# A change to a kernel

A Trainium2 kernel in Tile for eight cores. Each change is traced through the code before it is run; then its result is given, and at the end why.

## The inputs

From the reference program:

~~~python
kernel_name = 'mk_adaln_d1_jaxref_r2_014875'
~~~

The reference program's inputs, by name, type and shape, before any split over the cores:

~~~text
L0_attn_x: bfloat16 [8, 1024, 512]
L0_attn_ln_w: bfloat16 [2, 512]
L0_attn_ln_b: bfloat16 [2, 512]
L0_attn_in_proj_w: bfloat16 [2, 2192, 512]
L0_attn_conv_w: bfloat16 [2, 1152, 4]
L0_attn_conv_b: bfloat16 [2, 1152]
L0_attn_dt_bias: bfloat16 [2, 16]
L0_attn_A_log: bfloat16 [2, 16]
L0_attn_D: bfloat16 [2, 16]
L0_attn_rms_w: bfloat16 [2, 1024]
L0_attn_out_proj_w: bfloat16 [2, 512, 1024]
L0_ffn_W_r: bfloat16 [512, 512]
L0_ffn_W_k: bfloat16 [512, 512]
L0_ffn_W_v: bfloat16 [512, 512]
L0_ffn_mu_r: bfloat16 [512]
L0_ffn_mu_k: bfloat16 [512]
L0_c: bfloat16 [8, 512]
L0_wmod: bfloat16 [512, 3072]
~~~

## The kernel

This version passes the check below.

~~~python
import concourse.bass as bass
import concourse.tile as tile
from concourse import mybir
from concourse.masks import make_identity, make_upper_triangular
from concourse.kernels.custom_comms.mesh import tile_mesh_allgather_device
F32 = mybir.dt.float32
I32 = mybir.dt.int32
BF = mybir.dt.bfloat16
ACT = mybir.ActivationFunctionType
OP = mybir.AluOpType
D = 512
DI = 1024
NH = 16
HD = 64
DP = 2192
L = 1024
L_CH = L // 128
EPS = 1e-5
LN2 = 0.6931471805599453
GROUPS = [list(range(8))]
def input_shard_spec():
    b = ("core_a", "core_b", "hbm")
    return {"L0_attn_x": (b, None, None), "L0_c": (b, None)}
def kernel(tc, ins, outs):
    nc = tc.nc
    out = outs[0]
    x_in = ins["L0_attn_x"]
    v, s, g, t = nc.vector, nc.scalar, nc.gpsimd, nc.tensor
    with (
        tc.sbuf_pool(name="const", bufs=1) as const,
        tc.sbuf_pool(name="work", bufs=2) as work,
        tc.sbuf_pool(name="small", bufs=2) as small,
        tc.psum_pool(name="psum", bufs=2) as psum,
        tc.tile_pool(name="dram", bufs=3, space=bass.MemoryType.DRAM) as dram,
    ):
        PS_BUFS = {"p0": 2, "p1": 2, "h0": 1, "h1": 1, "f": 2}
        def P(tag, shape=(128, 512), dt=F32):
            return psum.tile(list(shape), dt, name=f"ps_{tag}", bufs=PS_BUFS[tag])
        def W(name, shape, dt=BF, bufs=2):
            return work.tile(list(shape), dt, name=name, bufs=bufs)
        def G2(l, shape, dt=BF):
            return work.tile(list(shape), dt, name=f"g2_{l}", bufs=5)
        def TH(l):
            return work.tile([128, 512], BF, name=f"th{l}", bufs=2)
        cr4 = W("sz0", [4, 128])
        nc.sync.dma_start(out=cr4[:], in_=ins["L0_c"][:, :].rearrange("o (k p) -> (o k) p", p=128))
        wm_view = ins["L0_wmod"][:, :].rearrange("(k p) n -> p k n", p=128)
        def load_wmod(i):
            res = []
            for q in range(2):
                w = G2(1, [128, 2, 512])
                nc.sync.dma_start(out=w[:], in_=wm_view[:, 2 * q:2 * q + 2, i * 512:(i + 1) * 512])
                res += [w[:, 0, :], w[:, 1, :]]
            return res
        def load_x(c, name="xt"):
            xt = W(name, [128, D])
            nc.sync.dma_start(out=xt[:], in_=x_in[0, c * 128:(c + 1) * 128, :])
            return xt
        wm_pre = {1: load_wmod(1)}
        x_pre = {0: load_x(0)}
        wm_pre[0] = load_wmod(0)
        winT, woT = [], []
        for l in range(2):
            winT.append(const.tile([128, 4, DP], BF, name=f"winT{l}"))
            woT.append(const.tile([128, 8, D], BF, name=f"woT{l}"))
        wf = {n: const.tile([128, 4, D], BF, name=f"w{n}T") for n in "rkv"}
        vrow = W("sz1", [40, 128], bufs=1)
        rows = ((0, ins["L0_attn_ln_w"][:, :].rearrange("l (k p) -> (l k) p", p=128)),
                (8, ins["L0_attn_ln_b"][:, :].rearrange("l (k p) -> (l k) p", p=128)),
                (16, ins["L0_attn_rms_w"][:, :].rearrange("l (k p) -> (l k) p", p=128)),
                (32, ins["L0_ffn_mu_r"][:].rearrange("(k p) -> k p", p=128)),
                (36, ins["L0_ffn_mu_k"][:].rearrange("(k p) -> k p", p=128)))
        for r0, ap in rows:
            nc.scalar.dma_start(out=vrow[r0:r0 + ap.shape[0]], in_=ap)
        rb = const.tile([128, 3, 2, NH], BF, name="rb")
        for i, n in enumerate(("dt_bias", "A_log", "D")):
            nc.gpsimd.dma_start(out=rb[:, i], in_=ins[f"L0_attn_{n}"][:, :].unsqueeze(0).to_broadcast([128, 2, NH]))
        wrow = W("sz0", [18, 512])
        nc.scalar.dma_start(out=wrow[:], in_=ins["L0_attn_conv_w"][:, :, :].rearrange("l (f p) q -> (l f) (p q)", p=128))
        for a, b in ((2176, 2192), (1024, 1600), (1600, 2176), (0, 1024)):
            nc.sync.dma_start_transpose(out=winT[0][:, :, a:b], in_=ins["L0_attn_in_proj_w"][0, a:b, :])
        nc.sync.dma_start_transpose(out=woT[0][:], in_=ins["L0_attn_out_proj_w"][0])
        def late_weights():
            for a, b in ((1024, 2192), (0, 1024)):
                nc.sync.dma_start_transpose(out=winT[1][:, :, a:b], in_=ins["L0_attn_in_proj_w"][1, a:b, :])
            nc.sync.dma_start_transpose(out=woT[1][:], in_=ins["L0_attn_out_proj_w"][1])
            for n in "krv":
                nc.sync.dma_start_transpose(out=wf[n][:], in_=ins[f"L0_ffn_W_{n}"][:, :])
        crow = const.tile([128, 1152], BF, name="crow")
        v.memset(crow[:], 0.0)
        for l in range(2):
            nc.gpsimd.dma_start(out=crow[32 * l:32 * l + 1], in_=ins["L0_attn_conv_b"][l].unsqueeze(0))
        ident = const.tile([128, 128], BF, name="ident")
        make_identity(nc, ident[:])
        mhalf = const.tile([128, 1], F32, name="mhalf")
        v.memset(mhalf[:], -0.5)
        pc0 = P("p0", (128, 4), BF)
        t.transpose(pc0[:], cr4[:], ident[0:4, 0:4])
        cf = small.tile([128, 4], F32, name="cf", bufs=1)
        th0 = small.tile([128, 4], F32, name="cth", bufs=1)
        s.activation(th0[:], pc0[:], ACT.Tanh, scale=0.5)
        v.tensor_scalar(out=cf[:], in0=pc0[:], scalar1=0.5, scalar2=None, op0=OP.mult)
        csf = const.tile([128, 4], F32, name="csf")
        v.scalar_tensor_tensor(out=csf[:], in0=th0[:], scalar=1.0, in1=cf[:], op0=OP.add, op1=OP.mult)
        cs = const.tile([128, 3, 4], BF, name="cs")
        for i in range(3):
            v.tensor_copy(out=cs[:, i], in_=csf[:])
            if i < 2:
                v.tensor_tensor(out=csf[:], in0=csf[:], in1=cs[:, i], op=OP.subtract)
        def make_csb(parts=3):
            res = []
            for i in range(parts):
                pb = TH(i % 2) if i < 2 else W("thf", [128, 512], bufs=1)
                v.tensor_copy(out=pb[:].rearrange("p (k m) -> p k m", k=4), in_=cs[:, i].unsqueeze(2).to_broadcast([128, 4, 128]))
                res.append(pb)
            return res
        csb = make_csb(1)
        def mod_row(i, csb, parts=3):
            w = wm_pre.pop(i, None) or load_wmod(i)
            ps = P("p1")
            for q in range(parts):
                for k in range(4):
                    t.matmul(ps[:], csb[q][:, 128 * k:128 * k + 128], w[k], start=q + k == 0, stop=q + k == parts + 2)
            return ps
        ca1 = const.tile([128, D], BF, name="ca1")
        v.tensor_scalar(out=ca1[:], in0=mod_row(1, csb, 1)[:], scalar1=1.0, scalar2=None, op0=OP.add)
        sa = const.tile([128, D], BF, name="sa")
        s.copy(out=sa[:], in_=mod_row(0, csb, 1)[:])
        pv0 = P("p0", (128, 40), BF)
        t.transpose(pv0[:], vrow[:], ident[0:40, 0:40])
        vcol = const.tile([128, 40], F32, name="vcol")
        v.tensor_copy(out=vcol[:], in_=pv0[:])
        lnw = [vcol[:, 0:4], vcol[:, 4:8]]
        lnb = [vcol[:, 8:12], vcol[:, 12:16]]
        rmsw = [vcol[:, 16:24], vcol[:, 24:32]]
        mur, muk = vcol[:, 32:36], vcol[:, 36:40]
        dtb, negA, diag = [], [], []
        for l in range(2):
            dtb.append(rb[:, 0, l])
            na = const.tile([128, NH], F32, name=f"negA{l}")
            s.activation(na[:], rb[:, 1, l], ACT.Exp)
            v.tensor_scalar(out=na[:], in0=na[:], scalar1=-1.0, scalar2=None, op0=OP.mult)
            negA.append(na)
        U = const.tile([128, 128], BF, name="U")
        make_upper_triangular(nc, U[:], 1.0, True)
        ones = const.tile([128, 128], BF, name="ones")
        g.memset(ones[:], 1.0)
        Lt, Rt, C0t, C1t, Btt, Pt, Ft = {}, {}, {}, {}, {}, {}, {}
        for i, key in enumerate(((0, 0), (0, 1), (1, 0), (1, 1))):
            lt = const.tile([99, 2, 128], BF, name=f"Lt{i}")
            if i == 0:
                g.memset(lt[:], 0.0)
                for q in range(2):
                    sl = lt[0:96, q, 64 * q:64 * q + 64]
                    g.affine_select(out=sl, in_=sl, compare_op=OP.is_ge, fill=-1e9, base=-32,
                                    pattern=[[-1, 64]], channel_multiplier=1)
                g.memset(lt[0:32], 0.0)
                g.memset(lt[96:99], 1.0)
                for q, fill in enumerate((0.0, -1e9)):
                    sl = lt[96:99, :, 64 * q:64 * q + 64]
                    g.affine_select(out=sl, in_=sl, compare_op=OP.is_ge, fill=fill, base=1,
                                    pattern=[[0, 2], [0, 64]], channel_multiplier=-1)
            else:
                v.tensor_copy(out=lt[:], in_=Lt[0, 0][:])
            Lt[key] = lt
            c0 = const.tile([128, 128], BF, name=f"C0{i}")
            c1 = const.tile([128, 128], BF, name=f"C1{i}")
            v.memset(c0[64:128], 0.0)
            v.memset(c1[0:64], 0.0)
            C0t[key], C1t[key] = c0, c1
            Ft[key] = const.tile([96, 128], BF, name=f"Ft{i}")
            pt = const.tile([128, 4, 32], BF, name=f"Pt{i}")
            v.memset(pt[:], 0.0)
            Pt[key] = pt
        for i in range(2):
            rt = const.tile([99, NH, 128], BF, name=f"Rt{i}")
            if i == 0:
                v.memset(rt[:], 0.0)
                r2 = rt[0:96].rearrange("p h (q t) -> p (h q) t", q=2)
                g.affine_select(out=r2, in_=r2, compare_op=OP.not_equal, fill=1.0, base=-32,
                                pattern=[[0, 2 * NH], [-1, 64]], channel_multiplier=1)
                for p0 in (0, -16):
                    g.affine_select(out=rt[0:32], in_=rt[0:32], compare_op=OP.not_equal, fill=-1.0, base=p0,
                                    pattern=[[-1, NH], [0, 128]], channel_multiplier=1)
                v.memset(rt[96:99, :, 0:64], 1.0)
            else:
                v.tensor_copy(out=rt[:], in_=Rt[0][:])
            Rt[i] = rt
            bt = const.tile([128, 192], BF, name=f"Bt{i}")
            v.memset(bt[:], 0.0)
            Btt[i] = bt
        hot = []
        for l in range(2):
            o = const.tile([128, 128], BF, name=f"hot{l}")
            v.memset(o[:], 0.0)
            v.memset(o[32 * l:32 * l + 1], 1.0)
            hot.append(o)
        pw0 = P("p0", (128, 4, 18), BF)
        wr = wrow[:].rearrange("r (p q) -> r q p", q=4)
        for q in range(4):
            t.transpose(pw0[:, q, :], wr[:, q, :], ident[0:18, 0:18])
        cw = const.tile([128, 18, 4], BF, name="cw")
        v.tensor_scalar(out=cw[:], in0=pw0[:].rearrange("p q f -> p f q"), scalar1=0.5, scalar2=None, op0=OP.mult)
        cwf = const.tile([128, 18, 4], F32, name="cwf")
        v.tensor_copy(out=cwf[:], in_=cw[:])
        def layer_consts(l, eng):
            cr = crow[32 * l:32 * l + 1]
            v.tensor_scalar(out=cr, in0=cr, scalar1=0.5, scalar2=None, op0=OP.mult)
            dg = const.tile([128, 36, 128], BF, name=f"diag{l}")
            wq = cw[:, 9 * l:9 * l + 9].rearrange("p f q -> p (f q)")
            wqf = cwf[:, 9 * l:9 * l + 9].rearrange("p f q -> p (f q)")
            for a in (32, 0, 8, 16, 24):
                b = min(a + 8, 36)
                if l == 0 and a in (8, 24):
                    for i in range(a, b):
                        s.activation(dg[:, i], ident[:], ACT.Copy, scale=wqf[:, i:i + 1])
                    continue
                eng.tensor_tensor(out=dg[:, a:b], in0=ident[:].unsqueeze(1).to_broadcast([128, b - a, 128]),
                                  in1=wq[:, a:b].unsqueeze(2).to_broadcast([128, b - a, 128]), op=OP.mult)
            diag.append(dg)
        late = {}
        def late_mod():
            csb2 = make_csb()
            def gate(i, mul):
                ps = mod_row(i, csb2)
                sg = G2(1, [128, D], F32)
                v.tensor_scalar(out=sg[:], in0=ps[:], scalar1=0.0, scalar2=2.0 * mul, op0=OP.is_ge, op1=OP.mult)
                v.tensor_scalar(out=sg[:], in0=sg[:], scalar1=-mul, scalar2=None, op0=OP.add)
                ab = G2(1, [128, D], F32)
                s.activation(ab[:], ps[:], ACT.Abs)
                v.tensor_scalar(out=ab[:], in0=ab[:], scalar1=0.25, scalar2=None, op0=OP.max)
                o = const.tile([128, D], BF, name=f"gate{i}")
                v.tensor_tensor(out=o[:], in0=sg[:], in1=ab[:], op=OP.mult)
                return o
            late["ga"] = gate(2, 1.0)
            late["gb"] = gate(5, 0.5)
            ps = P("p1")
            for j in range(8):
                if j % 4 == 0:
                    w = load_wmod(3 + j // 4)
                for k in range(4):
                    c0 = j % 4 * 128
                    t.matmul(ps[:, j:j + 1], w[k][:, c0:c0 + 128], cs[:, 0, k:k + 1], start=k == 0, stop=k == 3)
            sbc = const.tile([128, 8], F32, name="sbc")
            v.tensor_copy(out=sbc[:], in_=ps[:, 0:8])
            v.tensor_scalar(out=sbc[:, 4:8], in0=sbc[:, 4:8], scalar1=1.0, scalar2=None, op0=OP.add)
            late["sbc"] = sbc
        def fold_rms(l, eng):
            for k in range(8):
                eng.tensor_scalar(out=woT[l][:, k, :], in0=woT[l][:, k, :], scalar1=rmsw[l][:, k:k + 1], scalar2=None,
                                op0=OP.mult)
        def stats(src, sf):
            st = small.tile([128, 6], F32, name=f"st{sf}")
            v.bn_stats(out=st[:], in_=src)
            mv = small.tile([128, 2], F32, name=f"mv{sf}")
            v.bn_aggr(out=mv[:], in_=st[:])
            rs = small.tile([128, 1], F32, name=f"rs{sf}")
            v.tensor_scalar(out=rs[:], in0=mv[:, 1:2], scalar1=EPS, scalar2=None, op0=OP.add)
            g.tensor_tensor(out=rs[:], in0=rs[:], in1=mhalf[:], op=OP.pow)
            return mv, rs
        def layernorm(src, sf):
            mv, rs = stats(src, sf)
            n = W(f"hn{sf}", [128, D], bufs=1)
            v.tensor_scalar(out=n[:], in0=src, scalar1=mv[:, 0:1], scalar2=rs[:], op0=OP.subtract, op1=OP.mult)
            return n
        def transposed(src, wcol, bcol, dst, off, tag):
            ps = P(tag, (128, 4, 128), BF)
            for k in range(4):
                t.transpose(ps[:, k, :], src[:, k * 128:(k + 1) * 128], ident[:])
            for k in range(4):
                if k % 2:
                    s.activation(dst[:, k, off:off + 128], ps[:, k, :], ACT.Identity, scale=wcol[:, k:k + 1],
                                 bias=bcol[:, k:k + 1])
                else:
                    v.tensor_scalar(out=dst[:, k, off:off + 128], in0=ps[:, k, :], scalar1=wcol[:, k:k + 1],
                                    scalar2=bcol[:, k:k + 1], op0=OP.mult, op1=OP.add)
        hres = {}
        state = [[None, None], [None, None]]
        rawprev = [None, None]
        def make_h0(c):
            hres[c] = W("h", [128, D], bufs=8)
            xt = x_pre.pop(c, None) or load_x(c)
            mv, rs = stats(xt[:], "x")
            h0 = W("h0t", [128, D], F32, bufs=1)
            v.scalar_tensor_tensor(out=h0[:], in0=xt[:], scalar=mv[:, 0:1], in1=ca1[:], op0=OP.subtract, op1=OP.mult)
            v.scalar_tensor_tensor(out=hres[c][:], in0=h0[:], scalar=rs[:], in1=sa[:], op0=OP.mult, op1=OP.add)
        def mamba_head(l, c):
            key = (l, c % 2)
            Wi = winT[l]
            ht = f"h{l}"
            if l == 0:
                make_h0(c)
            n = layernorm(hres[c][:], l)
            hT = W(f"hT{l}", [128, 4, 128])
            transposed(n, lnw[l], lnb[l], hT, 0, ht)
            pdt = P(ht, (128, NH))
            for k in range(4):
                t.matmul(pdt[:], hT[:, k, :], Wi[:, k, 2176:2192], start=k == 0, stop=k == 3)
            def sm(name, bufs=1):
                return small.tile([128, NH], F32, name=f"{name}{l}", bufs=bufs)
            X = sm("X")
            v.tensor_tensor(out=X[:], in0=pdt[:], in1=dtb[l], op=OP.add)
            u = sm("u")
            v.scalar_tensor_tensor(out=u[:], in0=X[:], scalar=-1.0, in1=X[:], op0=OP.mult, op1=OP.min)
            s.activation(u[:], u[:], ACT.Exp)
            y0 = sm("y0")
            v.tensor_scalar(out=y0[:], in0=u[:], scalar1=-0.30685282, scalar2=1.0, op0=OP.mult, op1=OP.add)
            v.tensor_tensor(out=y0[:], in0=y0[:], in1=u[:], op=OP.mult)
            E0 = sm("E0")
            s.activation(E0[:], y0[:], ACT.Exp)
            den, num = sm("den"), sm("num")
            v.scalar_tensor_tensor(out=den[:], in0=u[:], scalar=1.0, in1=E0[:], op0=OP.add, op1=OP.add)
            v.scalar_tensor_tensor(out=num[:], in0=u[:], scalar=1.0, in1=E0[:], op0=OP.add, op1=OP.subtract)
            v.reciprocal(out=den[:], in_=den[:])
            v.tensor_tensor(out=num[:], in0=num[:], in1=den[:], op=OP.mult)
            v.scalar_tensor_tensor(out=y0[:], in0=num[:], scalar=2.0, in1=y0[:], op0=OP.mult, op1=OP.add)
            dt = sm("dt")
            v.scalar_tensor_tensor(out=dt[:], in0=X[:], scalar=0.0, in1=y0[:], op0=OP.max, op1=OP.add)
            a = sm("a")
            v.tensor_tensor(out=a[:], in0=dt[:], in1=negA[l][:], op=OP.mult)
            ab = small.tile([128, 2, NH], BF, name=f"ab{l}")
            v.tensor_copy(out=ab[:, 0], in_=a[:])
            v.tensor_tensor(out=ab[:, 1], in0=a[:], in1=ab[:, 0], op=OP.subtract)
            ld = sm("ld")
            v.tensor_scalar(out=ld[:], in0=dt[:].bitcast(I32), scalar1=LN2 / 2 ** 23, scalar2=-(127 - 0.043) * LN2,
                            op0=OP.mult, op1=OP.add)
            E1 = sm("E0")
            s.activation(E1[:], ld[:], ACT.Exp)
            den, num = sm("den"), sm("num")
            v.tensor_tensor(out=den[:], in0=dt[:], in1=E1[:], op=OP.add)
            v.tensor_tensor(out=num[:], in0=dt[:], in1=E1[:], op=OP.subtract)
            v.reciprocal(out=den[:], in_=den[:])
            v.tensor_tensor(out=num[:], in0=num[:], in1=den[:], op=OP.mult)
            v.scalar_tensor_tensor(out=ld[:], in0=num[:], scalar=2.0, in1=ld[:], op0=OP.mult, op1=OP.add)
            raw = W(f"raw{l}", [128, 9, 131])
            if rawprev[l] is None:
                g.memset(raw[:, :, 0:3], 0.0)
            else:
                g.tensor_copy(out=raw[:, :, 0:3], in_=rawprev[l][:, :, 128:131])
            rawprev[l] = raw
            for f0 in (8, 0, 4):
                nf = 1 if f0 == 8 else 4
                ps = P(ht, (128, nf, 128))
                for f in range(nf):
                    for k in range(4):
                        o = DI + (f0 + f) * 128
                        t.matmul(ps[:, f, :], Wi[:, k, o:o + 128], hT[:, k, :], start=k == 0, stop=k == 3)
                s.copy(out=raw[:, f0:f0 + nf, 3:131], in_=ps[:])
            pc = P(ht, (128, 2, NH))
            for i, wgt in enumerate((U, ones)):
                for j in range(2):
                    t.matmul(pc[:, i], wgt[:], ab[:, j], start=j == 0, stop=j == 1)
            e = sm("e", 2)
            s.activation(e[:], pc[:, 0], ACT.Exp)
            dend = small.tile([128, 8], F32, name=f"dend{l}")
            s.activation(dend[0:64], pc[0:64, 1, 0:8], ACT.Exp)
            s.activation(dend[64:128], pc[64:128, 1, 8:16], ACT.Exp)
            cc = sm("cc")
            v.tensor_tensor(out=cc[:], in0=pc[:, 0], in1=ld[:], op=OP.subtract)
            P_ = Pt[key]
            v.tensor_copy(out=P_[:, 0, 0:NH], in_=cc[:])
            v.tensor_tensor(out=P_[:, 0, NH:32], in0=cc[:], in1=P_[:, 0, 0:NH], op=OP.subtract)
            v.tensor_copy(out=P_[:, 2, 0:NH], in_=pc[:, 0])
            v.tensor_tensor(out=P_[:, 2, NH:32], in0=pc[:, 0], in1=P_[:, 2, 0:NH], op=OP.subtract)
            wv = sm("wv", 2)
            v.tensor_tensor(out=wv[:], in0=pc[:, 1], in1=cc[:], op=OP.subtract)
            s.activation(wv[:], wv[:], ACT.Exp)
            pT = P(ht, (128, 128), BF)
            t.transpose(pT[:], P_[:].rearrange("p q h -> p (q h)"), ident[:])
            v.tensor_copy(out=Lt[key][0:32], in_=pT[0:32].unsqueeze(1).to_broadcast([32, 2, 128]))
            v.tensor_copy(out=Ft[key][64:96], in_=pT[64:96])
            pb = P(ht, (128, 128))
            t.matmul(pb[:], crow[:, 1024:1152], hot[l][:], start=True, stop=False)
            for k in range(4):
                t.matmul(pb[:], diag[l][:, 32 + k, :], raw[:, 8, k:k + 128], start=False, stop=k == 3)
            tb = W("tb", [128, 128])
            s.activation(tb[:], pb[:], ACT.Tanh)
            BC = W(f"BC{l}", [128, 128])
            v.scalar_tensor_tensor(out=BC[:], in0=tb[:], scalar=1.0, in1=pb[:], op0=OP.add, op1=OP.mult)
            nc.sync.dma_start(out=C0t[key][0:64], in_=BC[64:128])
            g.tensor_copy(out=C1t[key][64:128], in_=BC[64:128])
            return dict(hT=hT, e=e, dend=dend, wv=wv, raw=raw, BC=BC)
        def mamba_chunk(l, c, ctx):
            key = (l, c % 2)
            Wi, tag = winT[l], f"p{l}"
            hT, e, dend, wv, raw, BC = (ctx[n] for n in ("hT", "e", "dend", "wv", "raw", "BC"))
            C0, C1, Lc = C0t[key], C1t[key], Lt[key]
            last = l == 1 and c == L_CH - 1
            Rc = Rt[l]
            nc.sync.dma_start(out=Rc[96:98].rearrange("o h t -> o (h t)"), in_=Ft[key][64:96, :])
            xs = W(f"xs{l}", [128, NH, HD])
            xs2 = xs[:].rearrange("p h d -> p (h d)")
            for n in range(2):
                px = P(tag)
                t.matmul(px[:], hot[l][:], crow[:, n * 512:(n + 1) * 512], start=True, stop=False)
                for f in range(4):
                    for k in range(4):
                        t.matmul(px[:, f * 128:(f + 1) * 128], raw[:, 4 * n + f, k:k + 128],
                                 diag[l][:, (4 * n + f) * 4 + k, :], start=False, stop=(k == 3 and f == 3))
                tx = TH(l)
                s.activation(tx[:], px[:], ACT.Tanh)
                v.scalar_tensor_tensor(out=xs2[:, n * 512:(n + 1) * 512], in0=tx[:], scalar=1.0, in1=px[:], op0=OP.add, op1=OP.mult)
            sz = W(f"sz{l}", [128, DI], bufs=2 - l)
            for n in range(2):
                pz = P(tag)
                for k in range(4):
                    t.matmul(pz[:], hT[:, k, :], Wi[:, k, n * 512:(n + 1) * 512], start=k == 0, stop=k == 3)
                tz = TH(l)
                s.activation(tz[:], pz[:], ACT.Tanh, scale=0.5)
                v.scalar_tensor_tensor(out=sz[:, n * 512:(n + 1) * 512], in0=tz[:], scalar=1.0, in1=pz[:], op0=OP.add, op1=OP.mult)
            if c < L_CH - 1:
                xw = G2(l, [128, NH, HD])
                g.tensor_tensor(out=xw[:], in0=xs[:], in1=wv[:].unsqueeze(2).to_broadcast([128, NH, HD]), op=OP.mult)
            xd = G2(l, [128, NH, HD])
            g.tensor_tensor(out=xd[:], in0=xs[:], in1=rb[:, 2, l].unsqueeze(2).to_broadcast([128, NH, HD]), op=OP.mult)
            pg = P(tag, (128, 2, 128))
            t.matmul(pg[:, 0, :], BC[:], C0[:], start=True, stop=True)
            t.matmul(pg[:, 1, :], BC[:], ident[:], start=True, stop=True)
            G = W(f"G{l}", [128, 128])
            s.copy(out=G[:], in_=pg[:, 0, :])
            Bt = Btt[l]
            s.copy(out=Bt[:, 64:128], in_=pg[:, 1, 0:HD])
            M = []
            for n in range(2):
                m = G2(l, [128, 8, 128])
                for q in range(2):
                    pe = P(tag, (128, 8, 64))
                    t.matmul(pe[:], Lc[:, q, :], Rc[:, 8 * n:8 * n + 8, 64 * q:64 * q + 64], start=True, stop=True)
                    s.activation(m[:, :, 64 * q:64 * q + 64], pe[:], ACT.Exp)
                v.tensor_tensor(out=m[:], in0=m[:], in1=G[:].unsqueeze(1).to_broadcast([128, 8, 128]), op=OP.mult)
                M.append(m)
            Sf, Sb = state[l]
            t1 = None
            if c > 0:
                t1 = G2(l, [128, NH, HD])
                for n, Cn in enumerate((C0, C1)):
                    pi = P(tag, (128, 8, HD))
                    t.matmul(pi[:].rearrange("p h d -> p (h d)"), Cn[:], Sb[:], start=True, stop=True)
                    v.tensor_tensor(out=t1[:, 8 * n:8 * n + 8], in0=pi[:],
                                    in1=e[:, 8 * n:8 * n + 8].unsqueeze(2).to_broadcast([128, 8, HD]), op=OP.mult)
                if not last:
                    g.tensor_tensor(out=t1[:], in0=t1[:], in1=xd[:], op=OP.add)
            if c < L_CH - 1:
                pst = P(tag)
                t.matmul(pst[:], Bt[:, 64:192], xw[:, 0:8, :].rearrange("p h d -> p (h d)"), start=True, stop=False)
                t.matmul(pst[:], Bt[:, 0:128], xw[:, 8:16, :].rearrange("p h d -> p (h d)"), start=False, stop=True)
                if c == 0:
                    Sf = const.tile([128, 512], F32, name=f"S{l}")
                    v.tensor_copy(out=Sf[:], in_=pst[:])
                else:
                    g.tensor_tensor(out=Sf[:].rearrange("p (h d) -> p h d", h=8), in0=Sf[:].rearrange("p (h d) -> p h d", h=8),
                                    in1=dend[:].unsqueeze(2).to_broadcast([128, 8, HD]), op=OP.mult)
                    v.tensor_tensor(out=Sf[:], in0=Sf[:], in1=pst[:], op=OP.add)
                Sb = W(f"Sb{l}", [128, 512], bufs=1)
                s.copy(out=Sb[:], in_=Sf[:])
                state[l] = [Sf, Sb]
            for n in range(2):
                py = P(tag)
                adds = [t1] if t1 is not None and not last else [xd] if t1 is None else [xd, t1]
                for i, ad in enumerate(adds):
                    t.matmul(py[:], ident[:], ad[:, 8 * n:8 * n + 8, :].rearrange("p h d -> p (h d)"), start=i == 0, stop=False)
                for h in range(8):
                    t.matmul(py[:, h * HD:(h + 1) * HD], M[n][:, h, :], xs[:, 8 * n + h, :], start=False, stop=h == 7)
                hs = slice(n * 512, (n + 1) * 512)
                v.tensor_tensor(out=sz[:, hs], in0=py[:], in1=sz[:, hs], op=OP.mult)
            sq = W("junk", [128, DI], bufs=1)
            ss = small.tile([128, 1], F32, name=f"ss{l}")
            s.activation(sq[:], sz[:], ACT.Square, accum_out=ss[:])
            v.tensor_scalar(out=ss[:], in0=ss[:], scalar1=1.0 / DI, scalar2=4 * EPS, op0=OP.mult, op1=OP.add)
            g.tensor_tensor(out=ss[:], in0=ss[:], in1=mhalf[:], op=OP.pow)
            pyt = P(tag, (128, 8, 128), BF)
            for k in range(8):
                t.transpose(pyt[:, k, :], sz[:, k * 128:(k + 1) * 128], ident[:])
            yT = G2(l, [128, 8, 128])
            if last:
                v.tensor_copy(out=yT[:], in_=pyt[:])
            else:
                s.copy(out=yT[:], in_=pyt[:])
            po = P(tag)
            for k in range(8):
                t.matmul(po[:], yT[:, k, :], woT[l][:, k, :], start=k == 0, stop=k == 7)
            v.scalar_tensor_tensor(out=hres[c][:], in0=po[:], scalar=ss[:], in1=hres[c][:], op0=OP.mult, op1=OP.add)
        fprev = [None]
        def ffn(c):
            ew = v if c == L_CH - 1 else g
            x1 = W("x1", [128, D], F32)
            ew.tensor_tensor(out=x1[:], in0=hres[c][:], in1=late["ga"][:], op=OP.mult)
            ew.tensor_tensor(out=x1[:], in0=x1[:], in1=load_x(c, "xf")[:], op=OP.add)
            n = layernorm(x1[:], "f")
            fT = W("fT", [128, 4, 130])
            if fprev[0] is None:
                g.memset(fT[:, :, 0:2], 0.0)
            else:
                g.tensor_copy(out=fT[:, :, 0:2], in_=fprev[0][:, :, 128:130])
            fprev[0] = fT
            sbc = late["sbc"]
            transposed(n, sbc[:, 4:8], sbc[:, 0:4], fT, 2, "f")
            dl = W("dl", [128, 4, 128], bufs=1)
            ew.tensor_tensor(out=dl[:], in0=fT[:, :, 2:130], in1=fT[:, :, 1:129], op=OP.subtract)
            mix = []
            for nm, mu in (("xk", muk), ("xr", mur)):
                m = W(nm, [128, 4, 128], bufs=1)
                for k in range(4):
                    v.scalar_tensor_tensor(out=m[:, k, :], in0=dl[:, k, :], scalar=mu[:, k:k + 1], in1=fT[:, k, 1:129],
                                           op0=OP.mult, op1=OP.add)
                mix.append(m)
            xk, xr = mix
            ka = W("ka", [128, 4, 128], bufs=1)
            pk = P("f", (128, 4, 128))
            for m in range(4):
                for k in range(4):
                    t.matmul(pk[:, m, :], wf["k"][:, k, m * 128:(m + 1) * 128], xk[:, k, :], start=k == 0, stop=k == 3)
            s.activation(ka[:], pk[:], ACT.Relu)
            s.activation(ka[:], ka[:], ACT.Square)
            pr = P("f")
            for k in range(4):
                t.matmul(pr[:], xr[:, k, :], wf["r"][:, k, :], start=k == 0, stop=k == 3)
            tr = W("thf", [128, 512], bufs=1)
            s.activation(tr[:], pr[:], ACT.Tanh, scale=0.5)
            pv = P("f")
            for k in range(4):
                t.matmul(pv[:], ka[:, k, :], wf["v"][:, k, :], start=k == 0, stop=k == 3)
            rv = W("rv", [128, D], F32, bufs=1)
            v.scalar_tensor_tensor(out=rv[:], in0=tr[:], scalar=1.0, in1=pv[:], op0=OP.add, op1=OP.mult)
            ew.tensor_tensor(out=rv[:], in0=rv[:], in1=late["gb"][:], op=OP.mult)
            o = W("o", [128, D])
            ew.tensor_tensor(out=o[:], in0=rv[:], in1=x1[:], op=OP.add)
            allo = dram.tile([8, 128, D], BF, name="allo")
            tile_mesh_allgather_device(tc, allo[:], o[:], "R P F -> S R P F", replica_groups=GROUPS)
            nc.sync.dma_start(out=out[:, c * 128:(c + 1) * 128, :], in_=allo[:])
        layer_consts(0, v)
        H = {(0, 0): mamba_head(0, 0)}
        fold_rms(0, v)
        for st in range(L_CH + 2):
            c0, c1, cf_ = st, st - 1, st - 2
            if 0 <= c1 < L_CH:
                H[1, c1] = mamba_head(1, c1)
            if c0 + 1 < L_CH:
                H[0, c0 + 1] = mamba_head(0, c0 + 1)
            if c0 < L_CH:
                mamba_chunk(0, c0, H[0, c0])
            if 0 <= c1 < L_CH:
                mamba_chunk(1, c1, H[1, c1])
            if 0 <= cf_ < L_CH:
                ffn(cf_)
            if st == 0:
                late_weights()
                layer_consts(1, g)
                fold_rms(1, g)
                late_mod()
~~~

## The check

Each version is built for the chip and then run in the instruction-level simulator with its race detector on. The run must end, and the outputs must be finite and agree with the reference within bounds. A version can fail by a data race, a semaphore race, a deadlock, NaN or inf, wrong values, a read of memory that it has not written, or a refusal by the build. The simulator fills memory that was never written with NaN and refuses most reads of bytes that still belong to an earlier tile. Tile gives a tile its slot at its first write; tiles of one tag take their slots in the order in which the code first writes them, while other ready work may be reordered; a deadlock over slots is found when the kernel is built.

## Change 1, to the kernel above

~~~diff
--- before.py
+++ after.py
@@ -33,7 +33,7 @@
         tc.psum_pool(name="psum", bufs=2) as psum,
         tc.tile_pool(name="dram", bufs=3, space=bass.MemoryType.DRAM) as dram,
     ):
-        PS_BUFS = {"p0": 2, "p1": 2, "h0": 1, "h1": 1, "f": 2}
+        PS_BUFS = {"a": 2, "p0": 2, "p1": 2, "h": 1, "f": 1}
         def P(tag, shape=(128, 512), dt=F32):
             return psum.tile(list(shape), dt, name=f"ps_{tag}", bufs=PS_BUFS[tag])
         def W(name, shape, dt=BF, bufs=2):
@@ -64,7 +64,7 @@
             winT.append(const.tile([128, 4, DP], BF, name=f"winT{l}"))
             woT.append(const.tile([128, 8, D], BF, name=f"woT{l}"))
         wf = {n: const.tile([128, 4, D], BF, name=f"w{n}T") for n in "rkv"}
-        vrow = W("sz1", [40, 128], bufs=1)
+        vrow = W("sz1", [40, 128])
         rows = ((0, ins["L0_attn_ln_w"][:, :].rearrange("l (k p) -> (l k) p", p=128)),
                 (8, ins["L0_attn_ln_b"][:, :].rearrange("l (k p) -> (l k) p", p=128)),
                 (16, ins["L0_attn_rms_w"][:, :].rearrange("l (k p) -> (l k) p", p=128)),
@@ -218,6 +218,10 @@
                 eng.tensor_tensor(out=dg[:, a:b], in0=ident[:].unsqueeze(1).to_broadcast([128, b - a, 128]),
                                   in1=wq[:, a:b].unsqueeze(2).to_broadcast([128, b - a, 128]), op=OP.mult)
             diag.append(dg)
+        mub = {}
+        for nm, mu in (("r", mur), ("k", muk)):
+            mub[nm] = const.tile([128, 4, 128], BF, name=f"mub{nm}")
+            g.tensor_copy(out=mub[nm][:], in_=mu.unsqueeze(2).to_broadcast([128, 4, 128]))
         late = {}
         def late_mod():
             csb2 = make_csb()
@@ -268,7 +272,7 @@
             for k in range(4):
                 t.transpose(ps[:, k, :], src[:, k * 128:(k + 1) * 128], ident[:])
             for k in range(4):
-                if k % 2:
+                if k:
                     s.activation(dst[:, k, off:off + 128], ps[:, k, :], ACT.Identity, scale=wcol[:, k:k + 1],
                                  bias=bcol[:, k:k + 1])
                 else:
@@ -287,7 +291,7 @@
         def mamba_head(l, c):
             key = (l, c % 2)
             Wi = winT[l]
-            ht = f"h{l}"
+            ht = "h"
             if l == 0:
                 make_h0(c)
             n = layernorm(hres[c][:], l)
@@ -391,7 +395,7 @@
             xs = W(f"xs{l}", [128, NH, HD])
             xs2 = xs[:].rearrange("p h d -> p (h d)")
             for n in range(2):
-                px = P(tag)
+                px = P("a")
                 t.matmul(px[:], hot[l][:], crow[:, n * 512:(n + 1) * 512], start=True, stop=False)
                 for f in range(4):
                     for k in range(4):
@@ -400,9 +404,9 @@
                 tx = TH(l)
                 s.activation(tx[:], px[:], ACT.Tanh)
                 v.scalar_tensor_tensor(out=xs2[:, n * 512:(n + 1) * 512], in0=tx[:], scalar=1.0, in1=px[:], op0=OP.add, op1=OP.mult)
-            sz = W(f"sz{l}", [128, DI], bufs=2 - l)
+            sz = W(f"sz{l}", [128, DI])
             for n in range(2):
-                pz = P(tag)
+                pz = P("a")
                 for k in range(4):
                     t.matmul(pz[:], hT[:, k, :], Wi[:, k, n * 512:(n + 1) * 512], start=k == 0, stop=k == 3)
                 tz = TH(l)
@@ -498,11 +502,10 @@
             dl = W("dl", [128, 4, 128], bufs=1)
             ew.tensor_tensor(out=dl[:], in0=fT[:, :, 2:130], in1=fT[:, :, 1:129], op=OP.subtract)
             mix = []
-            for nm, mu in (("xk", muk), ("xr", mur)):
+            for nm, mu in (("xk", mub["k"]), ("xr", mub["r"])):
                 m = W(nm, [128, 4, 128], bufs=1)
-                for k in range(4):
-                    v.scalar_tensor_tensor(out=m[:, k, :], in0=dl[:, k, :], scalar=mu[:, k:k + 1], in1=fT[:, k, 1:129],
-                                           op0=OP.mult, op1=OP.add)
+                v.tensor_tensor(out=m[:], in0=dl[:], in1=mu[:], op=OP.mult)
+                v.tensor_tensor(out=m[:], in0=m[:], in1=fT[:, :, 1:129], op=OP.add)
                 mix.append(m)
             xk, xr = mix
             ka = W("ka", [128, 4, 128], bufs=1)
@@ -528,23 +531,20 @@
             allo = dram.tile([8, 128, D], BF, name="allo")
             tile_mesh_allgather_device(tc, allo[:], o[:], "R P F -> S R P F", replica_groups=GROUPS)
             nc.sync.dma_start(out=out[:, c * 128:(c + 1) * 128, :], in_=allo[:])
+        items = [(0, 0), (0, 1), (0, 2), (1, 0), (0, 3), (1, 1), (0, 4), (1, 2), (0, 5), (1, 3), (0, 6), (1, 4), (0, 7),
+                 (1, 5), (1, 6), (1, 7)]
         layer_consts(0, v)
-        H = {(0, 0): mamba_head(0, 0)}
+        H = {(0, 0): mamba_head(0, 0), (0, 1): mamba_head(0, 1)}
         fold_rms(0, v)
-        for st in range(L_CH + 2):
-            c0, c1, cf_ = st, st - 1, st - 2
-            if 0 <= c1 < L_CH:
-                H[1, c1] = mamba_head(1, c1)
-            if c0 + 1 < L_CH:
-                H[0, c0 + 1] = mamba_head(0, c0 + 1)
-            if c0 < L_CH:
-                mamba_chunk(0, c0, H[0, c0])
-            if 0 <= c1 < L_CH:
-                mamba_chunk(1, c1, H[1, c1])
-            if 0 <= cf_ < L_CH:
-                ffn(cf_)
-            if st == 0:
+        for i, (l, c) in enumerate(items):
+            if i + 2 < len(items):
+                H[items[i + 2]] = mamba_head(*items[i + 2])
+            mamba_chunk(l, c, H.pop((l, c)))
+            if i == 0:
                 late_weights()
                 layer_consts(1, g)
                 fold_rms(1, g)
                 late_mod()
+            if i >= 1 and items[i - 1][0] == 1:
+                ffn(items[i - 1][1])
+        ffn(7)
~~~

### Trace

1. The diff, hunk by hunk.
 - `PS_BUFS`: PSUM tags become a 2, p0 2, p1 2, h 1, f 1.
 - `vrow` and `sz{l}`: tag `sz1` goes from one slot to two.
 - `mub`: two new const tiles [128, 4, 128] bf16, filled by gpsimd from `mur` and `muk`.
 - `transposed`: k = 2 moves from vector to scalar.
 - `ht = "h"`: both layers' heads share one PSUM slot.
 - `px` and `pz` move to tag `a`.
 - `ffn` mix: two `tensor_tensor` per operand replace four `scalar_tensor_tensor`.
 - Driver: an `items` list replaces the stage loop; heads run two items ahead, and `H.pop` hands over the context.

2. PSUM space: 2 + 2 + 2 + 1 + 1 = 8. The Trainium skill gives eight 2 KiB banks per partition. `pyt` is 8·128·2 = 2048 bytes, one bank, as is `pg`. The budget is exactly full and legal. Tag `f` with one slot: `ps` in `transposed`, then `pk`, `pr`, `pv` are used one after another. `pk` is read by Relu only, `pr` by Tanh only, and none of these needs a later `f` tile to be released. Closed. Tag `h`: `pdt`, three `ps`, `pc`, `pT`, `pb` per head. The longest-lived is `pc`, whose last read gives `wv`, ahead of `pT`'s first write. No read of it follows. Closed.

3. SBUF space, bytes per partition. Const: `winT` 35072, `woT` 16384, `wf` 12288, `diag` 18432, `Rt` 8192, `S` 4096, `crow` 2304, gates 2048, `ca1` and `sa` 2048, `Lt` 2048, `C0`/`C1` 2048, `Ft` and `Pt` 2048, `mub` 2048, and `Bt`, `U`, `ones`, `ident`, `hot`, `rb`, `cw`, `cwf`, `vcol` and scalars about 3000: about 112100. Work: `g2` 20480, `sz` 8192, `raw` 9432, `h` 8192, `xs` 8192, `th` 4096, `hT` 4096, `x1` 4096, the mix tiles with `ka` and `dl` 4096, `hn` 3072, and `xt`, `xf`, `fT`, `o`, `rv`, `h0t`, `Sb`, `junk` about 16400, and `thf`, `tb`, `BC`, `G` 3584: about 93900. Small is about 3100. The sum is about 209100 against the about 208 KiB given by the skill's size table. It fits by a little under 4 KiB.

4. `mub`: gpsimd reads `mu.unsqueeze(2)` from `vcol`, an SBUF tile written by `v.tensor_copy(out=vcol[:], in_=pv0[:])` much earlier. No PSUM operand reaches gpsimd. The result is bf16 and `muk` came from a bf16 transpose, so nothing is rounded there. In `ffn`, `m = dl*mu` rounds to bf16 before the add, a small extra rounding. Layouts agree: mu[k] is broadcast along the third dimension. `transposed` on scalar uses Identity with scale and bias columns, the same formula. Closed.

5. The driver, data order. `items[3]` = (1,0): its head is emitted at i = 1, after chunk (0,0) at i = 0 and after `late_weights`, so `hres[0]`, `winT[1]`, `diag[1]` exist. Middle trip: i = 7, (1,2), emits the head of items[9] = (1,3); chunk (0,3) came at i = 4. Last: (1,7) is items[15], head at i = 13, chunk (0,7) at i = 12. `ffn(c)` follows chunk (1,c) by one item, and `ffn(7)` closes. `rawprev` order per layer is ascending. All `hres` order is right.

6. The question left: can two heads of one layer be ahead of a chunk that still needs the first? Before the loop, heads (0,0) and (0,1) run. At i = 0, `H[items[i + 2]] = mamba_head(*items[i + 2])` gives items[2] = (0,2), and only then comes `mamba_chunk(0, 0, ...)`. So three layer-0 heads precede the first layer-0 chunk. In the old driver only the head (0,1) preceded chunk (0,0), so two slots sufficed.

7. Buffers by parity. `key = (l, c % 2)`: head (0,2) writes `Lt[0,0]`, `Ft[0,0]`, `C0t[0,0]`, `C1t[0,0]`, `Pt[0,0]`. Chunk (0,0) reads `C0t[key]`, `Lt[key]` and `Ft[key]` of that same key afterwards in program order. Tile orders these as the code writes them, so chunk (0,0) would get chunk 2's decays and C: wrong values, if the schedule exists at all.

8. Does it exist? Rotating tiles: `BC = W(f"BC{l}", [128, 128])` has two slots for `BC0`. Heads (0,0) and (0,1) take both. Head (0,2)'s `BC` first write therefore needs the release of one of the two, which comes after all that tile's accessors; head (0,1)'s `BC` is read by chunk (0,1)'s `pg` matmuls, and tag `p0` takes its tiles in code order, so they cannot run before chunk (0,0)'s `pg` is first written. The accessors of head (0,0)'s `BC` include chunk (0,0)'s `t.matmul(pg[:, 0, :], BC[:], C0[:], ...)`. That matmul reads `C0t[0,0]`, whose latest writer in code order is head (0,2)'s `nc.sync.dma_start(out=C0t[key][0:64], in_=BC[64:128])`, with in_ the third `BC`. So: the third BC's write waits for the pg matmul; the pg matmul waits for the DMA; the DMA waits for the third BC's write. That is a closed cycle.

9. Could reordering open it? `hT0` and `raw0` also have two slots, but their chunk (0,0) readers, `px` and `pz`, need only tag `a`, `TH(0)`, `xs` and `sz`, so they can be pulled forward and the third head can begin. `wv`'s reader `xw` likewise needs only `xs`, `wv` and a slot of tag `g2_0`, of which five are there. For `BC`, each of the three edges is a true data or slot dependency, and the first-write order of tag `p0` keeps the other `BC0` slot held too, so no order satisfies them.

10. Other places: at i = 1 and i = 2 the heads are (1,0) and (0,3); from there the items alternate, so at most two heads of a layer are pending until the tail. At i = 13, head (1,7) precedes chunk (1,5), with head (1,6) already emitted: the same three-deep pattern on layer 1 and key (1,1). It repeats the fault.

11. Weighing: PSUM, SBUF, the new mix and `mub` close. The stale `Lt`/`C0t` contents would give wrong values, but the slot cycle on `BC0` is certain on every schedule and is met when slots are assigned during the build. The forecast is a deadlock.

Verdict before the run: it deadlocks (chance of passing: 4 in 100).

### Result

The version deadlocked.

~~~text
concourse.bass_interp.DeadlockException: Deadlock detected!
Tile xf_3537 (needed by I-3538, InstDMACopy from kernel.py::57) is waiting for a slot of tag 'xf' (without tag= or offset=, a tile's tag is its name) of pool 'work' (bufs=2); all of that tag's slots are held by xf_2202, xf_2870.
Tile hn0_1919 (needed by I-1920, InstTensorScalarPtr from kernel.py::268) is waiting for a slot of tag 'hn0' (without tag= or offset=, a tile's tag is its name) of pool 'work' (bufs=1); all of that tag's slots are held by hn0_1338.
Tile mv0_3249 (needed by I-3250, InstBNStatsAggregate from kernel.py::260) is waiting for a slot of tag 'mv0' (without tag= or offset=, a tile's tag is its name) of pool 'small' (bufs=2); all of that tag's slots are held by mv0_1914, mv0_2582.
Tile BC0_763 (needed by I-764, InstTensorScalarPtr from kernel.py::383) is waiting for a slot of tag 'BC0' (without tag= or offset=, a tile's tag is its name) of pool 'work' (bufs=2); all of that tag's slots are held by BC0_453, BC0_604.
Tile xs0_1470 (needed by I-1491, InstTensorScalarPtr from kernel.py::406) is waiting for a slot of tag 'xs0' (without tag= or offset=, a tile's tag is its name) of pool 'work' (bufs=2); all of that tag's slots are held by xs0_1169, xs0_768.
Tile ps_a_1514 (needed by I-1515, InstMatmult from kernel.py::411) is waiting for a slot of tag 'ps_a' (without tag= or offset=, a tile's tag is its name) of pool 'psum' (bufs=2); all of that tag's slots are held by ps_a_1471, ps_a_1492.
If the tiles on a line above must be live at the same time, raise bufs= for their tag or give some of them another tag.
Core 0, ins I-765, InstDMACopy from kernel.py::384 deadlocked waiting for instruction I-764, InstTensorScalarPtr from kernel.py::383 to complete in instruction I-765
Core 0, ins I-766, InstTensorCopy from kernel.py::385 deadlocked waiting for instruction I-764, InstTensorScalarPtr from kernel.py::383 to complete in instruction I-766
[cut]
~~~

## Trying a fix

Step 8 found this cycle. BC0_763 is the third head's BC; BC0_453 and BC0_604 hold both slots, and I-765 and I-766 wait for its writer I-764. Steps 6 and 10 name the driver's order; a repair must run a chunk before the head two items later.

~~~diff
--- before.py
+++ after.py
@@ -538,7 +538,7 @@
         fold_rms(0, v)
         for i, (l, c) in enumerate(items):
+            mamba_chunk(l, c, H.pop((l, c)))
             if i + 2 < len(items):
                 H[items[i + 2]] = mamba_head(*items[i + 2])
-            mamba_chunk(l, c, H.pop((l, c)))
             if i == 0:
                 late_weights()
~~~

Head (0,2) now follows chunk (0,0), and head (1,7) follows chunk (1,5), so at most two heads of a layer are pending, matching two slots and two parities. Head (1,0) follows chunk (0,1) and late_weights. No tile is added: PSUM stays at eight banks, SBUF near 209100 of about 212,800 bytes. What remains is that narrow margin, the extra bf16 rounding of the mix, and a fault that the deadlock hid. Chance of passing: 88 in 100.

The patched version passed the check.

The run confirms that the build now orders every instruction and that the outputs agree; the patched version was not run on a chip. The patch cures the fault for the check. It gives up one item of lead: chunk i now precedes head i + 2. "a repair must run a chunk before the head two items later" is too strong: a third slot and a third parity set also break this cycle, untried here.

## Why change 1 failed

The rule comes from the code: `Lt`, `Ft`, `C0t` and `C1t` are keyed by `c % 2`, and `BC0` has two slots, so one layer can hold two heads whose chunk is not yet written. Before the change, beyond the current chunk's own head, at most one further head of a layer was written before that chunk. More `BC0` slots alone would leave chunk (0,0) using chunk 2's `Lt`, `Ft` and `C0t` (not run).

On a chip. The build stops while the instructions are being ordered, so no program exists and nothing reaches a chip.

The trace in hindsight. The forecast was right. Steps 6 to 8 decided it. Two slips do not touch it. Step 2's list for tag `h` leaves out the `ps` written in `transposed(n, lnw[l], lnb[l], hT, 0, ht)`, so a head writes eight `h` tiles, not seven; that `ps` is read out before `pdt` can be computed, so one slot still suffices. Step 6 says that only the head (0,1) preceded chunk (0,0) in the old driver; head (0,0) did too, which makes the two heads that two slots hold.

Step 9's reasoning that `hT0` and `raw0` would not stop the third head earlier is borne out, since that head reached its `BC` write. Step 3's near-limit total rests on estimated small tiles; the printed message raises no space refusal, and the patched version, which has the same tiles, passed. Step 10's second place, head (1,7) before chunk (1,5), recounts correctly from `items`; the printed message does not show it, and the patched version lacks it because chunk (1,5) now comes first.

To carry over. When a change moves a producer further ahead of its consumer, count per layer how many producers are written before the oldest consumer, and compare that with both the slots of each rotating tag and the modulus of every keyed persistent buffer. A third producer over a modulus of two meets the first one's data even where slots could be added.
